# Log-linear gated attention, layer norms, then a two-step recurrent gated layer

A Trainium2 kernel in raw Bass, and a series of changes to it. Each change is traced through the code, then its result is given.

The kernel records one instruction list per engine in a Python loop over steps `s`, then replays the lists in `block.sync`, `block.tensor`, `block.vector`, `block.scalar` and `block.gpsimd`. The first phase takes 4096 tokens as 32 chunks of 128: `project` and `tokens` make queries, keys, values and gates per pair of chunks, `scores`, `weights` and `weigh` form the products inside a chunk, and `keys`, `inter` and `state` carry level states between chunks. The second phase turns the normalised rows with `turn_block`, runs two gate passes with `gates`, and finishes with `outputs`, `out_stats` and `out_norm`; its buffers reuse the first phase's SBUF space. Weights and activations for the large products are split into a high and a low part, multiplied three ways. Each `run` raises its engine's semaphore by one and returns the count as a token, which other engines, or the same one, await through `wait`.

## The inputs

The reference program's inputs, by name, type and shape:

~~~text
L0_attn_x: float32 [2, 2048, 256]
L0_attn_Wq: float32 [1024, 256]
L0_attn_Wk: float32 [1024, 256]
L0_attn_Wv: float32 [256, 256]
L0_attn_Wdl: float32 [192, 256]
L0_attn_Wdt: float32 [16, 256]
L0_attn_Wout: float32 [256, 256]
L0_attn_A_log: float32 [16]
L0_attn_dt_bias: float32 [16]
L0_attn_Lp: float32 [16, 12]
L0_attn_ln_g: float32 [256]
L0_attn_ln_b: float32 [256]
L0_ffn_wf: float32 [256, 256]
L0_ffn_uf: float32 [256, 256]
L0_ffn_bf: float32 [256]
L0_ffn_wi: float32 [256, 256]
L0_ffn_ui: float32 [256, 256]
L0_ffn_bi: float32 [256]
L0_ffn_wc: float32 [256, 256]
L0_ffn_uc: float32 [256, 256]
L0_ffn_bc: float32 [256]
L0_ffn_wo: float32 [256, 256]
L0_ffn_uo: float32 [256, 256]
L0_ffn_bo: float32 [256]
L0_ffn_in_c: float32 [256]
~~~

## The kernel

This version passes the check below.

~~~python
import numpy as np
import concourse.bass as bass
from concourse import mybir
from contextlib import ExitStack
P = 128
F32 = mybir.dt.float32
F32R = mybir.dt.float32r
ALU = mybir.AluOpType
ACT = mybir.ActivationFunctionType
AX = mybir.AxisListType
H = 16
LV = 12
NL = LV + 1
NT = 4096
NC = NT // P
CB = 16
NSG = NC // 2
NEG = -1.0e30
LN2_64 = 64.0 * float(np.log(2.0))
TINY = 2.0 ** -64
EPS = 1e-5
C_TRI, C_ONE, C_ID = 0, 128, 256
C_MC, C_MF, C_NC, C_NF, C_OWN, C_EPS = 384, 408, 488, 496, 512, 520
C_HALF, C_END = 521, 522
B_LP, B_BI, B_AL, B_G, B_B, B_BO = 0, 208, 416, 432, 688, 944
B_END = 1200
def heads_of(g):
    return [8 * (g // 2) + (g % 2) + 2 * i for i in range(4)]
class Engine:
    def __init__(self, name, sem):
        self.name, self.sem, self.count, self.todo, self.seen = name, sem, 0, [], {}
    def wait(self, *tokens):
        for sem, value in [t for t in tokens if t is not None]:
            if self.seen.get(sem.name, 0) < value:
                self.seen[sem.name] = value
                self.todo.append(lambda e, s=sem, v=value: e.wait_ge(s, v))
    def run(self, *instructions):
        for f in instructions[:-1]:
            self.todo.append(f)
        self.count += 1
        self.todo.append(lambda e, f=instructions[-1]: f(e).then_inc(self.sem, 1))
        return (self.sem, self.count)
    def weave(self, *jobs):
        most = max([len(ins) for _, ins in jobs] + [1])
        order = sorted(((n + 0.5) * most / len(ins), k, n) for k, (_, ins) in enumerate(jobs) for n in range(len(ins)))
        tokens = [None] * len(jobs)
        for _, k, n in order:
            waits, ins = jobs[k]
            if n == 0:
                self.wait(*waits)
            if n == len(ins) - 1:
                tokens[k] = self.run(ins[n])
            else:
                self.todo.append(ins[n])
        return tokens
    def replay(self, e):
        for f in self.todo:
            f(e)
def bc(ap, axis, n):
    shape = list(ap.shape)
    shape.insert(axis, n)
    return ap.unsqueeze(axis).broadcast_to(shape)
def program(nc, x, xT, wqk, wtok, wout, wffn, cst, bcv, fv, out):
    ctx = ExitStack()
    with ctx:
        def sb(name, shape, dt=F32):
            return ctx.enter_context(nc.sbuf_tensor(name, shape, dt))
        def sem(name):
            return ctx.enter_context(nc.semaphore(name))
        banks = [ctx.enter_context(nc.psum_tensor(f"bank{i}", [P, 512], F32)) for i in range(8)]
        PB, XB, YB, MB = banks[1:3], banks[3], banks[4:6], banks[6:8]
        xs = sb("xs", [P, NC, 256])
        wH, wL = [sb(n, [P, 2, 2048], F32R) for n in ("wH", "wL")]
        wtH, wtL = [sb(n, [P, 2, 464], F32R) for n in ("wtH", "wtL")]
        xt = [sb(f"xt{i}", [P, 2, 256]) for i in range(3)]
        wo = sb("wo", [P, 2, 256])
        cs = sb("cs", [P, C_END])
        bv = sb("bv", [P, B_END])
        fvs = sb("fvs", [P, 8])
        yf = sb("yf", [P, 256])
        yt = sb("yt", [P, 256])
        oo = sb("oo", [P, 256])
        nn = sb("nn", [P, 256])
        x1 = sb("x1", [P, 256])
        st1 = sb("st1", [P, 6])
        mv1 = sb("mv1", [P, 2])
        lr1 = sb("lr1", [P, 1])
        rs1 = sb("rs1", [P, 1])
        st2 = sb("st2", [P, 6])
        mv2 = sb("mv2", [P, 2])
        lr2 = sb("lr2", [P, 1])
        rs2 = sb("rs2", [P, 1])
        b0 = sb("b0", [P, 2, 3])
        c0H, c0L = [sb(n, [P, 2, 2], F32R) for n in ("c0H", "c0L")]
        mv3 = sb("mv3", [P, NC, 2])
        rs3 = sb("rs3", [P, NC])
        lr3 = sb("lr3", [P, NC])
        first = ExitStack()
        def sb(name, shape, dt=F32):
            return first.enter_context(nc.sbuf_tensor(name, shape, dt))
        xH, xL = [[sb(f"{n}{i}", [P, 2, 256], F32R) for i in range(2)] for n in ("xH", "xL")]
        QT = [sb(f"QT{i}", [P, 8, 256]) for i in range(2)]
        KT = [sb(f"KT{i}", [P, 8, 256]) for i in range(2)]
        Kt = sb("Kt", [P, 1024])
        V = [sb(f"V{i}", [P, 2, 256]) for i in range(3)]
        Vw = [sb(f"Vw{i}", [P, 2, 256]) for i in range(2)]
        pre = sb("pre", [P, 2, 208])
        t1 = sb("t1", [P, 2, 208])
        t2 = sb("t2", [P, 2, 208])
        t3 = sb("t3", [P, 2, 208])
        t4 = sb("t4", [P, 2, 208])
        t5 = sb("t5", [P, 2, 208])
        ll = sb("ll", [P, 2, 208])
        eA = sb("eA", [P, H])
        gg = sb("gg", [P, 2, H])
        cgt = sb("cgt", [P, 2, 2 * H])
        ncg = [sb(f"ncg{i}", [P, 2, H]) for i in range(2)]
        dcol = sb("dcol", [P, 2, H])
        dv = sb("dv", [P, 2, H])
        dec = [sb(f"dec{i}", [P, 2, 8]) for i in range(2)]
        coef = [sb(f"coef{i}", [P, 2, H, 4]) for i in range(2)]
        lfp = sb("lfp", [P, 1280])
        lcp = sb("lcp", [P, 384])
        Lf = [sb(f"Lf{i}", [P, H, 16]) for i in range(4)]
        Lc = [sb(f"Lc{i}", [P, H, 8]) for i in range(4)]
        X = [sb(f"X{i}", [P, 512]) for i in range(3)]
        E = [sb(f"E{i}", [P, 512]) for i in range(2)]
        W = [sb(f"W{i}", [P, 512]) for i in range(2)]
        S = sb("S", [P, 8, 4, 16])
        Sd = sb("Sd", [P, 8, 2, 64])
        zt = sb("zt", [P, 1024])
        zr = [sb(f"zr{i}", [P, 256]) for i in range(2)]
        first.close()
        def sb(name, shape, dt=F32):
            return ctx.enter_context(nc.sbuf_tensor(name, shape, dt))
        yH, yL = [[[sb(f"{n}{t}{i}", [P, 2, 512], F32R) for i in range(2)] for t in range(2)] for n in ("yH", "yL")]
        gb = [[sb(f"g{i}{n}", [P, 512]) for n in range(3)] for i in range(2)]
        c1 = [sb(f"c1{i}", [P, 2, 512]) for i in range(2)]
        c1H, c1L, c2H, c2L = [[sb(f"{n}{i}", [P, 2, 512], F32R) for i in range(2)] for n in ("c1H", "c1L", "c2H", "c2L")]
        cu = [sb(f"cu{i}", [P, 256]) for i in range(2)]
        hh = [sb(f"hh{i}", [P, 512]) for i in range(2)]
        st3 = sb("st3", [P, 4, 6])
        ident = cs[:, C_ID:C_ID + 128]
        PE = Engine("tensor", sem("s_pe"))
        DV = Engine("vector", sem("s_dve"))
        AC = Engine("scalar", sem("s_act"))
        GP = Engine("gpsimd", sem("s_pool"))
        SY = Engine("sync", sem("s_sync"))
        def load(name, *pairs):
            s = sem(name)
            for o, i in pairs:
                SY.todo.append(lambda e, o=o, i=i: e.dma_start(o, i).then_inc(s, 16))
            return (s, 16 * len(pairs))
        def kt(ap):
            return ap.rearrange("(k p) n -> p k n", p=P)
        l_cst = load("l_cst", (cs[:, :], cst), (bv[:, :], bcv), (fvs[:, :], fv))
        xv = x.rearrange("(n p) d -> p n d", p=P)
        l_x, l_xt = [], []
        def load_xt(sg):
            SY.wait(T.get(("split", sg - 3)))
            l_xt.append(load(f"l_xt{sg}", (xt[sg % 3][:, :, :], kt(xT)[:, :, 256 * sg:256 * sg + 256])))
        wt0, w0 = QT[0][:, :, :].rearrange("p m t -> p (m t)"), [QT[1], KT[1]]
        T = {}
        l_wt = load("l_wt", (wt0[:, 0:928].rearrange("p (k n) -> p k n", k=2), kt(wtok)))
        load_xt(0)
        w0v = [t[:, :, :].rearrange("p m t -> p (m t)") for t in w0]
        l_wq = [load(f"l_wq{i}", *[(w0v[k][:, 512 * i:512 * i + 512], kt(wqk)[:, k, 512 * i:512 * i + 512])
                                   for k in range(2)]) for i in (0, 2, 1, 3)]
        l_wq = [l_wq[i] for i in (0, 2, 1, 3)]
        load_xt(1)
        for sg in range(NSG):
            l_x.append(load(f"l_x{sg}", (xs[:, 2 * sg:2 * sg + 2, :], xv[:, 2 * sg:2 * sg + 2, :])))
            if sg == 0:
                l_wo = load("l_wo", (wo[:, :, :], kt(wout)))
        load_xt(2)
        free = {"Q0": None, "Q1": None, "Q2": None, "Q3": None, "Y0": None, "Y1": None, 0: None, 1: None}
        turn = [0]
        def misc():
            m = turn[0] % 2
            turn[0] += 1
            return m, MB[m], free[m]
        def mm(o, a, b, start=True, stop=True):
            return lambda e: e.matmul(o, a, b, start=start, stop=stop)
        def tr(o, i):
            return lambda e: e.transpose(o, i, ident)
        def act(o, i, f, **kw):
            return lambda e: e.activation(o, i, f, **kw)
        def tt(o, a, b, op):
            return lambda e: e.tensor_tensor(o, a, b, op)
        def ts(o, a, s1, s2, op0, op1=None):
            if op1 is None:
                return lambda e: e.tensor_scalar(o, a, s1, None, op0)
            return lambda e: e.tensor_scalar(o, a, s1, s2, op0, op1)
        def stt(o, a, s, b, op0, op1):
            return lambda e: e.scalar_tensor_tensor(out=o, in0=a, scalar=s, in1=b, op0=op0, op1=op1)
        def cp(o, i):
            return lambda e: e.tensor_copy(o, i)
        T["Sd0"] = GP.run(lambda e: e.memset(Sd[:, :, :, :], 0.0))
        AC.todo.append(lambda e: e.preload_act_table_set("natural_log_exp_and_others"))
        AC.wait(l_cst)
        T["eA"] = AC.run(act(eA[:, :], bv[:, B_AL:B_AL + H], ACT.Exp))
        def split(hi, lo, src, waits, low=GP):
            AC.wait(*waits)
            a = AC.run(act(hi, src, ACT.Copy))
            low.wait(a, *waits)
            return low.run(tt(lo, src, hi, ALU.subtract))
        def mm3(o, aH, aL, bH, bL, start=True, stop=True):
            return [mm(o, aH, bH, start, False), mm(o, aH, bL, False, False), mm(o, aL, bH, False, stop)]
        def split_x(sg):
            i = sg % 2
            T["split", sg] = split(xH[i][:, :, :], xL[i][:, :, :], xt[sg % 3][:, :, :],
                                   [l_xt[sg], T.get(("projected", sg - 2))], DV)
            if sg + 3 < NSG:
                load_xt(sg + 3)
        def split_wt():
            v = wt0[:, 0:928].rearrange("p (k n) -> p k n", k=2)
            T["wt"] = split(wtH[:, :, :], wtL[:, :, :], v, [l_wt], DV)
        def split_wq(i, low):
            c = slice(512 * i, 512 * i + 512)
            for k in range(2):
                T["wq", i] = split(wH[:, k, c], wL[:, k, c], w0v[k][:, c], [l_wq[i]], low)
        def project(sg, j):
            n = j % 4 if sg == 0 else 0
            b, Q, qb = sg % 2, banks[n], f"Q{n}"
            q = j % 2 == 0
            m0 = j if q else 8 + j - 1
            waits = [T["split", sg], T["wq", m0 // 4], free[qb]]
            ins = []
            for i in range(2):
                c = slice(128 * (m0 + i), 128 * (m0 + i) + 128)
                for k in range(2):
                    ins += mm3(Q[:, 256 * i:256 * i + 256], wH[:, k, c], wL[:, k, c], xH[b][:, k, :], xL[b][:, k, :],
                               k == 0, k == 1)
            done, = yield [(waits, ins)]
            if j == 7:
                T["projected", sg] = done
            src = Q[:, :].rearrange("p (m t) -> p m t", m=2)
            if q:
                AC.wait(done, T.get(("heads", sg - 2)), T["wq", 3] if sg else T["wt"])
                free[qb] = AC.run(act(QT[b][:, m0:m0 + 2, :], src, ACT.Copy, scale=0.125))
                T["QT", sg, j] = free[qb]
            else:
                AC.wait(done, T.get(("heads", sg - 2)), T["wq", 3] if sg else T["wt"])
                free[qb] = AC.run(act(KT[b][:, m0 - 8:m0 - 6, :], src, ACT.Copy))
                T["KT", sg, j] = free[qb]
        def tokens(sg, j):
            b = sg % 2
            if j not in (0, 3):
                yield []
            if j == 0:
                ms = [misc() for c in range(2)]
                dones = yield [([T["split", sg], T["wt"], wb], [
                    f for k in range(2) for f in mm3(
                        B[:, 0:464], xH[b][:, k, 128 * c:128 * c + 128], xL[b][:, k, 128 * c:128 * c + 128],
                        wtH[:, k, :], wtL[:, k, :], k == 0, k == 1)]) for c, (m, B, wb) in enumerate(ms)]
                for c, ((m, B, wb), done) in enumerate(zip(ms, dones)):
                    DV.wait(done, l_cst)
                    a = DV.run(tt(pre[:, c, :], B[:, 256:464], bv[:, B_LP:B_LP + 208], ALU.mult))
                    AC.wait(done, T.get(("wv", sg - 3)), a)
                    free[m] = AC.run(act(V[sg % 3][:, c, :], B[:, 0:256], ACT.Copy))
                T["V", sg], T["pre"] = free[m], a
            if j == 1:
                DV.wait(T["pre"])
                a = DV.run(tt(pre[:, :, :], pre[:, :, :], bc(bv[:, B_BI:B_BI + 208], 1, 2), ALU.add))
                DV.wait(a)
                a = DV.run(stt(t1[:, :, :], pre[:, :, :], -1.0, pre[:, :, :], ALU.mult, ALU.max))
                AC.wait(a)
                a = AC.run(act(t2[:, :, :], t1[:, :, :], ACT.Exp, scale=-1.0))
                T["u"] = a
                AC.wait(a)
                a = AC.run(act(t3[:, :, :], t2[:, :, :], ACT.Ln, bias=1.0))
                AC.wait(a)
                T["lw"] = AC.run(act(t4[:, :, :], t3[:, :, :], ACT.Exp, scale=-1.0))
            if j == 2:
                DV.wait(T["u"])
                a = DV.run(ts(t1[:, :, :], t2[:, :, :], 1.0, None, ALU.add))
                DV.wait(a)
                b1 = DV.run(stt(t5[:, :, :], t1[:, :, :], -1.0, t2[:, :, :], ALU.add, ALU.subtract))
                DV.wait(b1, T["lw"])
                a = DV.run(tt(t4[:, :, :], t4[:, :, :], t5[:, :, :], ALU.mult))
                DV.wait(a)
                a = DV.run(tt(t3[:, :, :], t3[:, :, :], t4[:, :, :], ALU.subtract))
                T["t3"] = a
            if j == 8:
                DV.wait(T["t3"])
                T["sp"] = DV.run(stt(t3[:, :, :], pre[:, :, :], 0.0, t3[:, :, :], ALU.max, ALU.add))
                sp4 = t3[:, :, :].rearrange("p c (h l) -> p c h l", l=NL)
                DV.wait(T["sp"], T["eA"])
                T["gg"] = DV.run(stt(gg[:, :, :], sp4[:, :, :, LV], -1.0, bc(eA[:, :], 1, 2), ALU.mult, ALU.mult))
                b1 = DV.run(ts(t1[:, :, :], t3[:, :, :], TINY, None, ALU.max))
                T["xm"] = DV.run(ts(t4[:, :, :], pre[:, :, :], LN2_64, 0.0, ALU.add, ALU.min))
                AC.wait(b1)
                T["ln"] = AC.run(act(t2[:, :, :], t1[:, :, :], ACT.Ln))
            if j == 3:
                m, B, wb = misc()
                g2 = gg[:, :, :].rearrange("p c h -> p (c h)")
                done, = yield [([T["gg"], l_cst, wb], [mm(B[:, 0:32], cs[:, C_TRI:C_TRI + 128], g2),
                                                      mm(B[:, 32:64], cs[:, C_ONE:C_ONE + 128], g2)])]
                DV.wait(done, T.get("cgt_used"))
                free[m] = T["cgt"] = DV.run(cp(cgt[:, :, :].rearrange("p a n -> p (a n)"), B[:, 0:64]))
            if j == 4:
                cg = cgt[:, 0, :].rearrange("p (c h) -> p c h", c=2)
                tot = cgt[:, 1, :].rearrange("p (c h) -> p c h", c=2)
                DV.wait(T["cgt"], T.get("ll_used"), T["ln"], T.get(("exp", sg - 2)), T.get("dcol_used"))
                T["ncg", sg] = DV.run(ts(ncg[b][:, :, :], cg, -1.0, None, ALU.mult))
                a1 = DV.run(tt(dcol[:, :, :], tot, cg, ALU.subtract))
                a = DV.run(tt(t2[:, :, :], t2[:, :, :], t4[:, :, :], ALU.add))
                DV.wait(a)
                cgc = cgt[:, 0, :]
                T["ll"] = DV.run(tt(ll[:, :, :].rearrange("p c (h l) -> p (c h) l", l=NL),
                                    t2[:, :, :].rearrange("p c (h l) -> p (c h) l", l=NL),
                                    bc(cgc, 2, NL), ALU.add))
                AC.wait(a1, T["cgt"], T["ll"], T.get(("state", sg - 2)), T.get(("inter", sg - 2)), T.get("dv_used"))
                a = AC.run(act(dv[:, :, :], dcol[:, :, :], ACT.Exp))
                T["dcol_used"] = T["dv"] = a
                AC.run(act(dec[b][0:64, :, :], cgt[0:64, 1, :].rearrange("p (c q e) -> p c q e", c=2, e=2)[:, :, :, 0],
                           ACT.Exp))
                T["dec", sg] = T["cgt_used"] = AC.run(
                    act(dec[b][64:128, :, :], cgt[64:128, 1, :].rearrange("p (c q e) -> p c q e", c=2, e=2)[:, :, :, 1],
                        ACT.Exp))
                T["coef", sg] = AC.run(
                    act(coef[b][:, :, :, :].rearrange("p c h b -> p (c h) b"),
                        ll[:, :, :].rearrange("p c (h l) -> p (c h) l", l=NL)[:, :, 8:12], ACT.Exp))
            if j in (5, 7):
                c = (j - 5) // 2
                l3 = ll[:, c, :].rearrange("p (h l) -> p h l", l=NL)
                GP.wait(T["ll"], l_cst, T.get("red"))
                a = GP.run(tt(lfp[:, :].rearrange("p (h s l) -> p h s l", h=H, s=16), bc(l3[:, :, 0:5], 2, 16),
                              bc(cs[:, C_MF:C_MF + 80].rearrange("p (s l) -> p s l", l=5), 1, H), ALU.mult))
                b1 = GP.run(tt(lcp[:, :].rearrange("p (h s l) -> p h s l", h=H, s=8), bc(l3[:, :, 5:8], 2, 8),
                               bc(cs[:, C_MC:C_MC + 24].rearrange("p (s l) -> p s l", l=3), 1, H), ALU.mult))
                T["prod"] = (a, b1)
                if c == 1:
                    T["ll_used"] = b1
                T["todo"] = (2 * sg + c, a, b1)
            if j == 5:
                DV.wait(T["dv"], T["V", sg], T.get(("state", sg - 2)))
                T["Vw", sg] = T["dv_used"] = DV.run(
                    tt(Vw[b][:, :, :].rearrange("p c (h d) -> p (c h) d", h=H),
                       V[sg % 3][:, :, :].rearrange("p c (h d) -> p (c h) d", h=H),
                       bc(dv[:, :, :].rearrange("p c h -> p (c h)"), 2, 16), ALU.mult))
        def reduce_levels(ci, a, b1):
            n = ci % 4
            DV.wait(a, b1, T.get(("xbuilt", ci - 4)))
            a = DV.run(lambda e: e.tensor_reduce(Lf[n][:, :, :], lfp[:, :].rearrange("p (h s l) -> p h s l", h=H, s=16),
                                                 AX.X, ALU.add))
            b1 = DV.run(lambda e: e.tensor_reduce(Lc[n][:, :, :], lcp[:, :].rearrange("p (h s l) -> p h s l", h=H, s=8),
                                                  AX.X, ALU.add))
            T["red"] = b1
            DV.wait(a, b1)
            DV.run(tt(Lf[n][:, :, :], Lf[n][:, :, :], bc(cs[:, C_NF:C_NF + 16], 1, H), ALU.add))
            T["L", ci] = DV.run(tt(Lc[n][:, :, :], Lc[n][:, :, :], bc(cs[:, C_NC:C_NC + 8], 1, H), ALU.add))
        def exponents(G):
            ci, g = G // 4, G % 4
            c, h0, i = ci % 2, heads_of(G % 4)[0], G % 3
            x4 = X[i][:, :].rearrange("p (h b s) -> p h b s", h=4, b=8)
            GP.wait(T["L", ci], T.get(("xt", G - 3)))
            a = GP.run(tt(x4, bc(Lf[ci % 4][:, h0:h0 + 7:2, :], 2, 8),
                          cs[:, C_OWN:C_OWN + 8].unsqueeze(1).unsqueeze(3).broadcast_to([P, 4, 8, 16]), ALU.mult))
            GP.wait(a)
            T["x", G] = GP.run(tt(x4, x4, bc(Lc[ci % 4][:, h0:h0 + 7:2, :], 3, 16), ALU.add))
            if g == 3:
                T["xbuilt", ci] = T["x", G]
        def qk_ready(sg):
            return [T["QT", sg, 6], T["KT", sg, 7]]
        def scores(G):
            ci, g, i = G // 4, G % 4, G % 2
            sg, c, b = ci // 2, ci % 2, (ci // 2) % 2
            hs = heads_of(g)
            r = 64 * (hs[0] % 2)
            PE.wait(T.get(("w", G - 2)), *qk_ready(sg))
            T["p", G] = PE.run(*[
                mm(PB[i][:, 128 * n:128 * n + 128], KT[b][r:r + 64, h // 2, 128 * c:128 * c + 128],
                   QT[b][r:r + 64, h // 2, 128 * c:128 * c + 128]) for n, h in enumerate(hs)])
            PE.wait(T["x", G], T.get(("e", G - 1)))
            T["xt", G] = PE.run(*[tr(XB[:, 128 * n:128 * n + 128], X[G % 3][:, 128 * n:128 * n + 128])
                                  for n in range(4)])
            AC.wait(T["xt", G], T["ncg", sg], T.get(("w", G - 2)))
            T["e", G] = AC.run(*[act(E[i][:, 128 * n:128 * n + 128], XB[:, 128 * n:128 * n + 128], ACT.Exp,
                                     bias=ncg[b][:, c, h:h + 1]) for n, h in enumerate(hs)])
            if c == 1 and g == 3:
                T["exp", sg] = T["e", G]
        def weights(G):
            i = G % 2
            DV.wait(T["p", G], T["e", G], T.get(("y", G - 2)))
            T["w", G] = DV.run(tt(W[i][:, :], PB[i][:, :], E[i][:, :], ALU.mult))
        def weigh(G):
            ci, g, i = G // 4, G % 4, G % 2
            sg, c, b = ci // 2, ci % 2, (ci // 2) % 2
            waits = [T["w", G], T["V", sg]]
            if g == 0:
                waits.append(free[f"Y{ci % 2}"])
            T["y", G], = yield [(waits, [mm(YB[ci % 2][:, 16 * h:16 * h + 16], W[i][:, 128 * n:128 * n + 128],
                                            V[sg % 3][:, c, 16 * h:16 * h + 16]) for n, h in enumerate(heads_of(g))])]
            if c == 1 and g == 3:
                T["wv", sg] = T["y", G]
        def keys(ci):
            sg, c, b = ci // 2, ci % 2, (ci // 2) % 2
            ms = [misc() for n in range(2)]
            dones = yield [(qk_ready(sg) + [w], [tr(B[:, 128 * q:128 * q + 128], KT[b][:, 4 * n + q, 128 * c:128 * c + 128])
                                                for q in range(4)]) for n, (m, B, w) in enumerate(ms)]
            for n, ((m, B, w), done) in enumerate(zip(ms, dones)):
                AC.wait(done, T.get("kt_used"))
                free[m] = AC.run(act(Kt[:, 512 * n:512 * n + 512], B[:, :], ACT.Copy))
            T["kt"] = free[m]
        def inter(ci):
            cc = ci % CB
            sg, c, b = ci // 2, ci % 2, (ci // 2) % 2
            nb = cc.bit_length()
            if nb == 0:
                return
            zs, ms, jobs = [], [], []
            for e2 in range(2):
                m, B, wb = misc()
                ms.append(m)
                jobs.append(([T["Sd"], wb], [
                    mm(B[:, 128 * p:128 * p + 32 * nb], QT[b][:, 4 * e2 + p, 128 * c:128 * c + 128],
                       Sd[:, 4 * e2 + p, :, 0:16 * nb]) for p in range(4)]))
            dones = yield jobs
            for e2, (m, done) in enumerate(zip(ms, dones)):
                B = MB[m]
                DV.wait(done, T["coef", sg], T.get("zr_done"))
                n = 8 * nb * 16
                for e in range(2):
                    zv = zt[:, n * e2:n * e2 + n].rearrange("p (q e n) -> p q e n", q=4, e=2)[:, :, e, :]
                    zsrc = B[:, :].rearrange("p (q n) -> p q n", q=4)[:, :, 16 * nb * e:16 * nb * e + 16 * nb]
                    free[m] = DV.run(tt(zv.rearrange("p q (b d) -> p q b d", d=16),
                                        zsrc.rearrange("p q (b d) -> p q b d", d=16),
                                        bc(coef[b][:, c, 8 * e2 + e:8 * e2 + 8:2, 0:nb], 3, 16), ALU.mult))
                zs.append(free[m])
            T["S_read"] = done
            if c == 1:
                T["inter", sg] = free[m]
            DV.wait(*zs, T.get(("yf", ci - 2)))
            T["zr", ci] = T["zr_done"] = DV.run(lambda e: e.tensor_reduce(
                zr[ci % 2][:, :].rearrange("p (h d) -> p h d", d=16),
                zt[:, 0:16 * nb * 16].rearrange("p (h b d) -> p h d b", h=H, d=16), AX.X, ALU.add))
        def state(ci):
            cc = ci % CB
            sg, c, b = ci // 2, ci % 2, (ci // 2) % 2
            if cc < CB - 1:
                nb, z = cc.bit_length(), ((cc + 1) & -(cc + 1)).bit_length() - 1
                m, B, wb = misc()
                done, = yield [([T["kt"], T["Vw", sg], wb],
                                [mm(B[:, 32 * p:32 * p + 32], Kt[:, 128 * p:128 * p + 128],
                                    Vw[b][:, c, 32 * p:32 * p + 32]) for p in range(8)])]
                T["kt_used"] = done
                DV.wait(T["dec", sg], T.get("Sd"), T.get("S"))
                a = None
                if nb:
                    s3 = S[:, :, 0:nb, :].rearrange("p q b d -> p q (b d)")
                    a = DV.run(tt(s3, s3, bc(dec[b][:, c, :], 2, 16 * nb), ALU.mult))
                DV.wait(done, a)
                for e2 in range(2):
                    r = slice(64 * e2, 64 * e2 + 64)
                    src = B[r, 0:256].rearrange("p (q n) -> p q n", q=8)[:, :, 16 * e2:16 * e2 + 16]
                    if z == 0:
                        a = DV.run(cp(S[r, :, 0, :], src))
                    else:
                        a = DV.run(tt(S[r, :, z, :], src, S[r, :, 0, :], ALU.add))
                free[m] = a
                for l in range(1, z):
                    DV.wait(a)
                    a = DV.run(tt(S[:, :, z, :], S[:, :, z, :], S[:, :, l, :], ALU.add))
                if z:
                    DV.wait(a)
                    a = DV.run(lambda e: e.memset(S[:, :, 0:z, :], 0.0))
                T["S"] = a
                AC.wait(a, T.get("S_read"), T["Sd0"])
                nx = (cc + 1).bit_length()
                for e2 in range(2):
                    r = slice(64 * e2, 64 * e2 + 64)
                    T["Sd"] = AC.run(act(Sd[r, :, e2, 0:16 * nx], S[r, :, 0:nx, :].rearrange("p q b d -> p q (b d)"),
                                         ACT.Copy))
                if c == 1:
                    T["state", sg] = a
            elif c == 1:
                T["state", sg] = T["S"]
        def gather(ci):
            cc = ci % CB
            DV.wait(T["y", 4 * ci + 3], T.get("yt_done"))
            if cc:
                DV.wait(T["zr", ci])
                T["yf", ci] = DV.run(tt(yf[:, :], YB[ci % 2][:, 0:256], zr[ci % 2][:, :], ALU.add))
            else:
                T["yf", ci] = DV.run(cp(yf[:, :], YB[ci % 2][:, 0:256]))
            free[f"Y{ci % 2}"] = T["yf", ci]
        def turn_y(ci):
            done, = yield [([free[f"Y{ci % 2}"], T["yf", ci]], [
                tr(YB[ci % 2][:, 128 * k:128 * k + 128], yf[:, 128 * k:128 * k + 128]) for k in range(2)])]
            T["yt_done"] = done
            AC.wait(done, T.get("op_done"))
            free[f"Y{ci % 2}"] = T["yt"] = AC.run(act(yt[:, :], YB[ci % 2][:, 0:256], ACT.Copy))
        def norm(o, i, st, mv, lr, rs, key, used):
            a = DV.run(lambda e: e.bn_stats(st[:, :], i))
            DV.wait(a, used)
            a = DV.run(lambda e: e.bn_aggr(mv[:, :], st[:, :]))
            GP.wait(a, l_cst)
            a = GP.run(tt(lr[:, :], mv[:, 1:2], cs[:, C_EPS:C_EPS + 1], ALU.add))
            GP.wait(a)
            T[key] = GP.run(tt(rs[:, :], lr[:, :], cs[:, C_HALF:C_HALF + 1], ALU.pow))
        def out_proj(ci):
            done, = yield [([free[f"Y{ci % 2}"], T["yt"], l_wo], [
                mm(YB[ci % 2][:, 0:256], yt[:, 128 * k:128 * k + 128], wo[:, k, :], start=(k == 0), stop=(k == 1)) for k in range(2)])]
            T["op_done"] = done
            DV.wait(done, l_x[ci // 2])
            free[f"Y{ci % 2}"] = DV.run(tt(oo[:, :], YB[ci % 2][:, 0:256], xs[:, ci, :], ALU.add))
            DV.wait(free[f"Y{ci % 2}"])
            norm(None, oo[:, :], st1, mv1, lr1, rs1, "rs1", None)
        def normalise(ci):
            DV.wait(T["rs1"], T.get("nn_used"))
            a = DV.run(ts(nn[:, :], oo[:, :], mv1[:, 0:1], rs1[:, 0:1], ALU.subtract, ALU.mult))
            GP.wait(a, l_x[ci // 2], T.get("x1_used"))
            a = GP.run(tt(nn[:, :], nn[:, :], bv[:, B_G:B_G + 256], ALU.mult))
            GP.wait(a)
            a = GP.run(tt(nn[:, :], nn[:, :], bv[:, B_B:B_B + 256], ALU.add))
            GP.wait(a)
            T["x1"] = T["nn_used"] = GP.run(tt(x1[:, :], nn[:, :], xs[:, ci, :], ALU.add))
        def outer_stats(ci):
            DV.wait(T["x1"])
            norm(None, x1[:, :], st2, mv2, lr2, rs2, "rs2", None)
        def outer_norm(ci):
            DV.wait(T["rs2"])
            T["x2", ci] = T["x1_used"] = DV.run(
                ts(xs[:, ci, :], x1[:, :], mv2[:, 0:1], rs2[:, 0:1], ALU.subtract, ALU.mult))
        def together(parts):
            jobs = [next(p, None) for p in parts]
            tokens = PE.weave(*[q for js in jobs for q in js or []])
            for p, js in zip(parts, jobs):
                if js is not None:
                    mine, tokens = tokens[:len(js)], tokens[len(js):]
                    try:
                        p.send(mine)
                    except StopIteration:
                        pass
        tail = {5: gather, 9: normalise, 10: outer_stats, 12: outer_norm}
        turned = {7: turn_y, 8: out_proj}
        WF, WI, WC, UF, UI, UC, WO, UO = range(8)
        ring = [banks[0:3], [banks[3], banks[6], banks[7]]]
        bank_free = [[None] * 3, [None] * 3]
        c0 = fvs[:, 6:8]
        ov = out.rearrange("(t n p) d -> p t n d", t=2, p=P)
        s_out = sem("s_out")
        def wcol(n, mt=None):
            return slice(256 * n + 128 * mt, 256 * n + 128 * mt + 128) if mt is not None else slice(256 * n, 256 * n + 256)
        def load_ffn(n):
            SY.wait(T["split", NSG - 1], T.get(("wf", n - 3)))
            T["l_wf", n] = load(f"l_wf{n}", (xt[n % 3][:, :, :], wffn.rearrange("(k p) w n -> p k w n", p=P)[:, :, n, :]))
        def split_ffn(n):
            T["wf", n] = split(wH[:, :, wcol(n)], wL[:, :, wcol(n)], xt[n % 3][:, :, :],
                               [T["l_wf", n], T["projected", NSG - 1]])
        def first_bias():
            bank_free[0] = [free["Q0"], T["w", 4 * NC - 2], T["w", 4 * NC - 1]]
            bank_free[1] = [T["e", 4 * NC - 1], free[0], free[1]]
            over = [(e.sem, e.count) for e in (PE, DV, AC, GP)]
            for e in (PE, DV, AC, GP):
                e.wait(*over)
            a = split(c0H[:, :, :], c0L[:, :, :], bc(c0, 2, 2), [l_cst])
            PE.wait(bank_free[0][0], T["wf", 7], a)
            B = banks[0]
            ins = []
            for mt in range(2):
                for n in range(3):
                    for k in range(2):
                        o = 6 * mt + 2 * n
                        c = wcol(UF + n, mt)
                        ins += mm3(B[:, o:o + 2], wH[:, k, c], wL[:, k, c], c0H[:, k, :], c0L[:, k, :], k == 0, k == 1)
            done = PE.run(*ins)
            DV.wait(done)
            bank_free[0][0] = T["b0"] = DV.run(tt(b0[:, :, :].rearrange("p m n -> p (m n)"), B[:, 0:12:2], fvs[:, 0:6],
                                                  ALU.add))
        def turn_block(blk, t):
            i = blk % 2
            for k in range(2):
                PE.wait(free[f"Y{k}"], *[T["x2", 16 * t + 4 * blk + q] for q in range(4)])
                done = PE.run(*[tr(banks[4 + k][:, 128 * q:128 * q + 128],
                                   xs[:, 16 * t + 4 * blk + q, 128 * k:128 * k + 128]) for q in range(4)])
                T["y", t, blk] = free[f"Y{k}"] = split(yH[t][i][:, k, :], yL[t][i][:, k, :], banks[4 + k][:, :],
                                                       [done, T.get(("out", blk - 2))], DV)
        def gates(blk, t, mt):
            i, y = mt, blk % 2
            res = []
            for n in range(3):
                PE.wait(bank_free[i][n], T["y", t, blk])
                ops = [(wH[:, k, wcol(WF + n, mt)], wL[:, k, wcol(WF + n, mt)], yH[t][y][:, k, :], yL[t][y][:, k, :])
                       for k in range(2)]
                if t:
                    ops += [(wH[:, k, wcol(UF + n, mt)], wL[:, k, wcol(UF + n, mt)], c1H[y][:, k, :], c1L[y][:, k, :])
                            for k in range(2)]
                ins = [f for q, o in enumerate(ops) for f in mm3(ring[i][n][:, :], *o, q == 0, q == len(ops) - 1)]
                if t:
                    PE.todo += ins[:6]
                    PE.wait(T["c1", blk, 0], T["c1", blk, 1])
                    ins = ins[6:]
                done = PE.run(*ins)
                AC.wait(done, T["b0"], T.get(("cell", i)))
                bias = fvs[:, 3 * mt + n:3 * mt + n + 1] if t else b0[:, mt, n:n + 1]
                bank_free[i][n] = AC.run(act(gb[i][n][:, :], ring[i][n][:, :], ACT.Tanh if n == 2 else ACT.Sigmoid,
                                             bias=bias))
                res.append(bank_free[i][n])
            DV.wait(*res)
            a = DV.run(tt(gb[i][1][:, :], gb[i][1][:, :], gb[i][2][:, :], ALU.mult))
            if t == 0:
                DV.wait(a, T.get(("gates1", blk - 2)), T.get(("c1", blk - 2, mt)))
                a = T["cell", i] = DV.run(stt(c1[y][:, mt, :], gb[i][0][:, :], c0[:, mt:mt + 1], gb[i][1][:, :],
                                              ALU.mult, ALU.add))
                T["c1", blk, mt] = split(c1H[y][:, mt, :], c1L[y][:, mt, :], c1[y][:, mt, :],
                                         [a, T.get(("gates1", blk - 2))])
            else:
                a1 = DV.run(tt(gb[i][0][:, :], gb[i][0][:, :], c1[y][:, mt, :], ALU.mult))
                DV.wait(a, a1)
                a = DV.run(tt(gb[i][1][:, :], gb[i][0][:, :], gb[i][1][:, :], ALU.add))
                T["cell", i] = T["c2", blk, mt] = split(c2H[y][:, mt, :], c2L[y][:, mt, :], gb[i][1][:, :],
                                                        [a, T.get(("out", blk - 2))])
                T["gates1", blk] = done
        def outputs(blk, q, slots):
            tt_ = 4 * blk + q
            i = tt_ % 2
            y = blk % 2
            c = slice(128 * q, 128 * q + 128)
            (Ba, fa), (Bb, fb) = [(s[0], s[1]) for s in slots]
            PE.wait(fa(), T["c2", blk, 0], T["c2", blk, 1])
            done = PE.run(*[f for k in range(2) for f in mm3(Ba[:, 0:256], c2H[y][:, k, c], c2L[y][:, k, c],
                                                             wH[:, k, wcol(UO)], wL[:, k, wcol(UO)], k == 0, k == 1)])
            DV.wait(done, T.get(("cu", i)))
            a0 = DV.run(tt(cu[i][:, :], Ba[:, 0:256], bv[:, B_BO:B_BO + 256], ALU.add))
            slots[0][2](a0)
            PE.wait(fb())
            done = PE.run(*[f for t in range(2) for k in range(2) for f in mm3(
                Bb[:, 256 * t:256 * t + 256], yH[t][y][:, k, c], yL[t][y][:, k, c],
                wH[:, k, wcol(WO)], wL[:, k, wcol(WO)], k == 0, k == 1)])
            h3 = hh[i][:, :].rearrange("p (t n) -> p t n", t=2)
            DV.wait(done, a0, T.get(("hh", i)))
            T["cu", i] = DV.run(tt(h3, Bb[:, :].rearrange("p (t n) -> p t n", t=2), bc(cu[i][:, :], 1, 2), ALU.add))
            slots[1][2](T["cu", i])
            AC.wait(T["cu", i])
            a = AC.run(act(hh[i][:, :], hh[i][:, :], ACT.Tanh))
            GP.wait(a)
            dst = xs[:, tt_:tt_ + 17:16, :]
            T["hh", i] = GP.run(tt(dst, dst, h3, ALU.add))
            T["out", blk] = done
        def out_stats(tt_):
            i = tt_ % 2
            DV.wait(T["hh", i])
            s2 = [DV.run(lambda e, t=t: e.bn_stats(st3[:, 2 * i + t, :], xs[:, tt_ + 16 * t, :])) for t in range(2)]
            DV.wait(*s2)
            for t in range(2):
                a = DV.run(lambda e, t=t: e.bn_aggr(mv3[:, tt_ + 16 * t, :], st3[:, 2 * i + t, :]))
            GP.wait(a)
            two = slice(tt_, tt_ + 17, 16)
            a = GP.run(tt(lr3[:, two], mv3[:, two, 1], cs[:, C_EPS:C_EPS + 1].broadcast_to([P, 2]), ALU.add))
            GP.wait(a)
            T["rs3", tt_] = GP.run(tt(rs3[:, two], lr3[:, two], cs[:, C_HALF:C_HALF + 1].broadcast_to([P, 2]), ALU.pow))
        def out_norm(tt_):
            DV.wait(T["rs3", tt_])
            for t in range(2):
                n = tt_ + 16 * t
                a = DV.run(ts(xs[:, n, :], xs[:, n, :], mv3[:, n, 0:1], rs3[:, n:n + 1], ALU.subtract, ALU.mult))
            SY.wait(a)
            SY.todo.append(lambda e: e.dma_start(ov[:, :, tt_, :], xs[:, tt_:tt_ + 17:16, :]).then_inc(s_out, 16))
        def output_stage(n):
            if 0 <= n < 16:
                if n < 12:
                    slots = [(banks[4 + y], lambda y=y: free[f"Y{y}"], lambda v, y=y: free.__setitem__(f"Y{y}", v))
                             for y in range(2)]
                else:
                    i = n % 2
                    slots = [(ring[i][y], lambda y=y, i=i: bank_free[i][y],
                              lambda v, y=y, i=i: bank_free[i].__setitem__(y, v)) for y in range(2)]
                outputs(n // 4, n % 4, slots)
            if 0 <= n - 1 < 16:
                out_stats(n - 1)
            if 0 <= n - 2 < 16:
                out_norm(n - 2)
        units = [("t", 0, 0), ("t", 0, 1), ("g", 0, 0, 0), ("g", 0, 0, 1)]
        n = 0
        for blk in range(4):
            tiles = [("o", n + k) for k in range(4)] if blk else [None] * 4
            n += 4 if blk else 0
            nxt = blk + 1 if blk < 3 else None
            units += [u for u in (tiles[0], ("g", blk, 1, 0), tiles[1], tiles[2], tiles[3],
                                  nxt and ("t", nxt, 0), ("g", blk, 1, 1), nxt and ("t", nxt, 1),
                                  nxt and ("g", nxt, 0, 0), nxt and ("g", nxt, 0, 1)) if u]
        while n < 18:
            units.append(("o", n))
            n += 1
        def unit():
            u = units.pop(0)
            if u[0] == "g":
                gates(*u[1:])
            elif u[0] == "t":
                turn_block(*u[1:])
            else:
                output_stage(u[1])
        NG = 4 * NC
        token_steps = [(11, 7), (0, 0), (0, 1), (1, 2), (3, 8), (4, 3), (5, 4), (6, 5)]
        split_wt()
        for s in range(-17, NG + 13):
            sg, j = (s + 9) // 8, (s + 9) % 8
            if 0 <= s - 1 < NG:
                weights(s - 1)
            products = T.pop("todo", None)
            if 0 <= s < NG:
                scores(s)
                if s % 8 == 7:
                    T["heads", s // 8] = T["p", s]
            parts = []
            if 1 <= sg < NSG:
                parts.append(project(sg, j))
            if s in (-12, -11, -10, -8):
                n = (-12, -11, -10, -8).index(s)
                parts += [project(0, 2 * n + k) for k in range(2)]
            if s % 8 == 7 and (s + 17) // 8 < NSG:
                split_x((s + 17) // 8)
            if s in (-15, -14):
                split_wq(2 * (s + 15), DV)
            if s == -11:
                split_wq(1, GP)
                split_wq(3, GP)
            if 0 <= s - NG + 10 < 8:
                load_ffn(s - NG + 10)
            if 0 <= s - NG + 8 < 8:
                split_ffn(s - NG + 8)
            if s == NG + 2:
                first_bias()
            if s >= NG + 3:
                unit()
            if 0 <= s < NG and s % 4 < 3:
                parts.append([keys, inter, state][s % 4](s // 4))
            if 0 <= s - 2 < NG:
                parts.append(weigh(s - 2))
            if 0 <= s + 2 < NG:
                exponents(s + 2)
            for d, f in turned.items():
                if s - d >= 0 and (s - d) % 4 == 0 and (s - d) // 4 < NC:
                    parts.append(f((s - d) // 4))
            for d, j in token_steps:
                if (s + 13 - d) % 8 == 0 and 0 <= (s + 13 - d) // 8 < NSG:
                    parts.append(tokens((s + 13 - d) // 8, j))
            together(parts)
            for d, f in tail.items():
                if s - d >= 0 and (s - d) % 4 == 0 and (s - d) // 4 < NC:
                    f((s - d) // 4)
            if products:
                reduce_levels(*products)
        while units:
            unit()
        SY.wait((s_out, 16 * 16))
        block = ctx.enter_context(nc.Block())
        @block.sync
        def _(e):
            SY.replay(e)
        @block.tensor
        def _(e):
            PE.replay(e)
        @block.vector
        def _(e):
            DV.replay(e)
        @block.scalar
        def _(e):
            AC.replay(e)
        @block.gpsimd
        def _(e):
            GP.replay(e)
def constants():
    c = np.zeros((P, C_END), np.float32)
    t = np.arange(P)
    c[:, C_TRI:C_TRI + 128] = t[:, None] <= t[None, :]
    c[:, C_ONE:C_ONE + 128] = 1.0
    c[:, C_ID:C_ID + 128] = np.eye(P)
    def level(a, b):
        v = a ^ b
        return int(v).bit_length()
    for p in range(P):
        for b in range(8):
            k = p // 16
            if b < k:
                c[p, C_MC + 3 * b + level(k, b) - 1] = 1.0
            if b > k:
                c[p, C_NC + b] = NEG
            if b == k:
                c[p, C_OWN + b] = 1.0
        for s in range(16):
            if s <= p % 16:
                c[p, C_MF + 5 * s + level(p % 16, s)] = 1.0
            else:
                c[p, C_NF + s] = NEG
    c[:, C_EPS] = EPS
    c[:, C_HALF] = -0.5
    return c
def kernel(**a):
    import concourse.bacc as bacc
    from concourse.bass_utils import run_bass_kernel_spmd
    a = {k: np.asarray(v) for k, v in a.items()}
    f = {k.replace("L0_attn_", "").replace("L0_ffn_", "f_"): v for k, v in a.items()}
    x = np.ascontiguousarray(f["x"].reshape(NT, 256))
    dlt = np.concatenate([f["Wdl"].reshape(H, LV, 256), f["Wdt"].reshape(H, 1, 256)], 1).reshape(H * NL, 256)
    lp = np.concatenate([f["Lp"], np.ones((H, 1), np.float32)], 1).reshape(-1)
    bi = np.concatenate([np.zeros((H, LV), np.float32), f["dt_bias"].reshape(H, 1)], 1).reshape(-1)
    row = np.concatenate([lp, bi, f["A_log"], f["ln_g"], f["ln_b"], f["f_bo"]])
    fv = np.concatenate([np.stack([f["f_bf"], f["f_bi"], f["f_bc"]], 1).reshape(2, P, 3).transpose(1, 0, 2).reshape(P, 6),
                         f["f_in_c"].reshape(2, P).T], 1)
    data = {
        "x": x,
        "xT": x.T,
        "wqk": np.concatenate([f["Wq"], f["Wk"]], 0).T,
        "wtok": np.concatenate([f["Wv"], dlt], 0).T,
        "wout": f["Wout"].T,
        "wffn": np.stack([f["f_" + n].T for n in ("wf", "wi", "wc", "uf", "ui", "uc", "wo", "uo")], 1),
        "cst": constants(),
        "bcv": np.broadcast_to(row, (P, B_END)),
        "fv": fv,
    }
    data = {k: np.ascontiguousarray(v) for k, v in data.items()}
    nc = bacc.Bacc("TRN2", target_bir_lowering=False, num_devices=1)
    aps = [nc.dram_tensor("in_" + k, v.shape, F32, kind="ExternalInput").ap() for k, v in data.items()]
    aps.append(nc.dram_tensor("out_0", (NT, 256), F32, kind="ExternalOutput").ap())
    program(nc, *aps)
    r = run_bass_kernel_spmd(nc, [{"in_" + k: v for k, v in data.items()}], core_ids=[0])
    return r.results[0]["out_0"].reshape(2, 2048, 256)
~~~

## The check

Each version is built for the chip and then run in the instruction-level simulator with its race detector on. The run must end, and the outputs must be finite and agree with the reference within bounds. A version can fail by a data race (a PSUM bank conflict among them), a semaphore race, a deadlock, NaN or inf, wrong values, a read of memory that it has not written, or a refusal by the build. The simulator fills memory that was never written with NaN and refuses most reads of bytes that still belong to an earlier tile.

## Change 1, to the kernel above

~~~diff
--- before.py
+++ after.py
@@ -215,10 +215,10 @@
         def split_wt():
             v = wt0[:, 0:928].rearrange("p (k n) -> p k n", k=2)
             T["wt"] = split(wtH[:, :, :], wtL[:, :, :], v, [l_wt], DV)
-        def split_wq(i, low):
+        def split_wq(i):
             c = slice(512 * i, 512 * i + 512)
             for k in range(2):
-                T["wq", i] = split(wH[:, k, c], wL[:, k, c], w0v[k][:, c], [l_wq[i]], low)
+                T["wq", i] = split(wH[:, k, c], wL[:, k, c], w0v[k][:, c], [l_wq[i]], DV)
         def project(sg, j):
             n = j % 4 if sg == 0 else 0
             b, Q, qb = sg % 2, banks[n], f"Q{n}"
@@ -254,11 +254,10 @@
                         B[:, 0:464], xH[b][:, k, 128 * c:128 * c + 128], xL[b][:, k, 128 * c:128 * c + 128],
                         wtH[:, k, :], wtL[:, k, :], k == 0, k == 1)]) for c, (m, B, wb) in enumerate(ms)]
                 for c, ((m, B, wb), done) in enumerate(zip(ms, dones)):
-                    DV.wait(done, l_cst)
-                    a = DV.run(tt(pre[:, c, :], B[:, 256:464], bv[:, B_LP:B_LP + 208], ALU.mult))
-                    AC.wait(done, T.get(("wv", sg - 3)), a)
-                    free[m] = AC.run(act(V[sg % 3][:, c, :], B[:, 0:256], ACT.Copy))
-                T["V", sg], T["pre"] = free[m], a
+                    DV.wait(done, l_cst, T.get(("wv", sg - 3)), T.get("ll_used"))
+                    DV.run(cp(V[sg % 3][:, c, :], B[:, 0:256]))
+                    free[m] = DV.run(tt(pre[:, c, :], B[:, 256:464], bv[:, B_LP:B_LP + 208], ALU.mult))
+                T["V", sg] = T["pre"] = free[m]
             if j == 1:
                 DV.wait(T["pre"])
                 a = DV.run(tt(pre[:, :, :], pre[:, :, :], bc(bv[:, B_BI:B_BI + 208], 1, 2), ALU.add))
@@ -280,9 +279,7 @@
                 a = DV.run(tt(t4[:, :, :], t4[:, :, :], t5[:, :, :], ALU.mult))
                 DV.wait(a)
                 a = DV.run(tt(t3[:, :, :], t3[:, :, :], t4[:, :, :], ALU.subtract))
-                T["t3"] = a
-            if j == 8:
-                DV.wait(T["t3"])
+                DV.wait(a)
                 T["sp"] = DV.run(stt(t3[:, :, :], pre[:, :, :], 0.0, t3[:, :, :], ALU.max, ALU.add))
                 sp4 = t3[:, :, :].rearrange("p c (h l) -> p c h l", l=NL)
                 DV.wait(T["sp"], T["eA"])
@@ -707,16 +704,12 @@
             parts = []
             if 1 <= sg < NSG:
                 parts.append(project(sg, j))
-            if s in (-12, -11, -10, -8):
-                n = (-12, -11, -10, -8).index(s)
-                parts += [project(0, 2 * n + k) for k in range(2)]
+            if -13 <= s < -9:
+                parts += [project(0, 2 * (s + 13) + k) for k in range(2)]
             if s % 8 == 7 and (s + 17) // 8 < NSG:
                 split_x((s + 17) // 8)
-            if s in (-15, -14):
-                split_wq(2 * (s + 15), DV)
-            if s == -11:
-                split_wq(1, GP)
-                split_wq(3, GP)
+            if s in (-15, -14, -12, -11):
+                split_wq({-15: 0, -14: 2, -12: 1, -11: 3}[s])
             if 0 <= s - NG + 10 < 8:
                 load_ffn(s - NG + 10)
             if 0 <= s - NG + 8 < 8:
~~~

This change moves the gpsimd `wL` splits of `split_wq` and the `V` copy to the vector engine, folds token step 8 into step 2, and respaces the opening `split_wq` and `project` calls. Two things are to be checked: whether every `T["wq", m0 // 4]` that `project(0, j)` looks up is already set, and whether the waits before the `V[sg % 3]` copy and on `free[m]` cover all users of both buffers.

`project(0, j)` is a generator, so its lookup happens in `together(parts)`, after that step's `split_wq`. At `s = -13` and -12, `j = 0..3` give `m0 = 0, 8, 2, 10`, so `m0 // 4` is 0 or 2, stored at -15 and -14. At -11 and -10, `j = 4..7` give `m0 = 4, 12, 6, 14`, so 1 or 3, stored at -12 and -11. Every key exists, and its vector count covers both `k` halves.

`V[sg % 3]` is read by `weigh` on the tensor engine and by the `Vw` product. The copy stands at step `8*sg - 13`; `T["wv", sg - 3]` was stored at `8*sg - 15` by that group's last `weigh`. The even chunk's `state` matmuls, with an earlier tensor count, waited for `T["Vw", sg]` of their group, so one wait covers both readers.

The bank's two readers, `cp` and the `pre` product, both run on the vector engine. `free[m]` is the second one's count, reached only when both have finished, and the bank's next user on the tensor engine waits for it, as `wb` or, in `keys`, as `w`. `T["V", sg]` likewise covers both chunk copies.

Verdict: it passes the check.

Result: the version passed the check.

## Change 2, to the kernel above

~~~diff
--- before.py
+++ after.py
@@ -91,7 +91,7 @@
         lr2 = sb("lr2", [P, 1])
         rs2 = sb("rs2", [P, 1])
         b0 = sb("b0", [P, 2, 3])
-        c0H, c0L = [sb(n, [P, 2, 2], F32R) for n in ("c0H", "c0L")]
+        c0H, c0L = [sb(n, [P, 2, 128], F32R) for n in ("c0H", "c0L")]
         mv3 = sb("mv3", [P, NC, 2])
         rs3 = sb("rs3", [P, NC])
         lr3 = sb("lr3", [P, NC])
@@ -552,23 +552,27 @@
         def first_bias():
             bank_free[0] = [free["Q0"], T["w", 4 * NC - 2], T["w", 4 * NC - 1]]
             bank_free[1] = [T["e", 4 * NC - 1], free[0], free[1]]
-            over = [(e.sem, e.count) for e in (PE, DV, AC, GP)]
+            over = [T["y", 4 * NC - 1], T["yf", NC - 1], T["e", 4 * NC - 1], T["x", 4 * NC - 1]]
             for e in (PE, DV, AC, GP):
                 e.wait(*over)
-            a = split(c0H[:, :, :], c0L[:, :, :], bc(c0, 2, 2), [l_cst])
-            PE.wait(bank_free[0][0], T["wf", 7], a)
-            B = banks[0]
-            ins = []
-            for mt in range(2):
-                for n in range(3):
-                    for k in range(2):
-                        o = 6 * mt + 2 * n
-                        c = wcol(UF + n, mt)
-                        ins += mm3(B[:, o:o + 2], wH[:, k, c], wL[:, k, c], c0H[:, k, :], c0L[:, k, :], k == 0, k == 1)
-            done = PE.run(*ins)
-            DV.wait(done)
-            bank_free[0][0] = T["b0"] = DV.run(tt(b0[:, :, :].rearrange("p m n -> p (m n)"), B[:, 0:12:2], fvs[:, 0:6],
-                                                  ALU.add))
+            PE.wait(*bank_free[0], T["wf", 7], T["c0"])
+            for B, c in ((banks[0][:, :], slice(256 * UF, 256 * UF + 512)), (banks[1][:, 0:256], wcol(UC))):
+                done = PE.run(*[f for k in range(2) for f in mm3(B, c0H[:, k, :], c0L[:, k, :], wH[:, k, c],
+                                                                 wL[:, k, c], k == 0, k == 1)])
+            DV.wait(done, l_cst)
+            d0, d1 = hh[0][:, :].rearrange("p (n t) -> p n t", t=128), cu[0][:, :].rearrange("p (n t) -> p n t", t=128)
+            bank_free[0][0] = DV.run(tt(d0, banks[0][:, :].rearrange("p (n t) -> p n t", t=128), bc(ident, 1, 4),
+                                        ALU.mult))
+            a = bank_free[0][1] = DV.run(tt(d1, banks[1][:, 0:256].rearrange("p (n t) -> p n t", t=128),
+                                            bc(ident, 1, 2), ALU.mult))
+            bv0 = b0[:, :, :].rearrange("p m n -> p n m")
+            DV.wait(a)
+            DV.run(lambda e: e.tensor_reduce(bv0[:, 0:2, :], d0.rearrange("p (n m) t -> p n m t", m=2), AX.X, ALU.add))
+            a = DV.run(lambda e: e.tensor_reduce(bv0[:, 2:3, :], d1.rearrange("p (n m) t -> p n m t", m=2), AX.X,
+                                                 ALU.add))
+            DV.wait(a)
+            b0f = b0[:, :, :].rearrange("p m n -> p (m n)")
+            T["b0"] = DV.run(tt(b0f, b0f, fvs[:, 0:6], ALU.add))
         def turn_block(blk, t):
             i = blk % 2
             for k in range(2):
@@ -678,9 +682,11 @@
             tiles = [("o", n + k) for k in range(4)] if blk else [None] * 4
             n += 4 if blk else 0
             nxt = blk + 1 if blk < 3 else None
-            units += [u for u in (tiles[0], ("g", blk, 1, 0), tiles[1], tiles[2], tiles[3],
-                                  nxt and ("t", nxt, 0), ("g", blk, 1, 1), nxt and ("t", nxt, 1),
-                                  nxt and ("g", nxt, 0, 0), nxt and ("g", nxt, 0, 1)) if u]
+            if nxt:
+                units += [u for u in (tiles[0], tiles[1], ("g", blk, 1, 0), tiles[2], tiles[3], ("t", nxt, 0),
+                                      ("g", blk, 1, 1), ("t", nxt, 1), ("g", nxt, 0, 0), ("g", nxt, 0, 1)) if u]
+            else:
+                units += [tiles[0], tiles[1], ("g", blk, 1, 0), ("g", blk, 1, 1), tiles[2], tiles[3]]
         while n < 18:
             units.append(("o", n))
             n += 1
@@ -721,8 +727,12 @@
                 load_ffn(s - NG + 10)
             if 0 <= s - NG + 8 < 8:
                 split_ffn(s - NG + 8)
+            if s == NG - 4:
+                T["c0"] = split(c0H[:, :, :], c0L[:, :, :], bc(c0, 2, 128), [l_cst])
             if s == NG + 2:
                 first_bias()
+                unit()
+                unit()
             if s >= NG + 3:
                 unit()
             if 0 <= s < NG and s % 4 < 3:
@@ -735,8 +745,11 @@
                 if s - d >= 0 and (s - d) % 4 == 0 and (s - d) // 4 < NC:
                     parts.append(f((s - d) // 4))
             for d, j in token_steps:
-                if (s + 13 - d) % 8 == 0 and 0 <= (s + 13 - d) // 8 < NSG:
-                    parts.append(tokens((s + 13 - d) // 8, j))
+                n = s + 13 - d
+                if n + 2 == 8 and d <= 4:
+                    parts.append(tokens(1, j))
+                elif n % 8 == 0 and 0 <= n // 8 < NSG and not (n == 8 and d <= 4):
+                    parts.append(tokens(n // 8, j))
             together(parts)
             for d, f in tail.items():
                 if s - d >= 0 and (s - d) % 4 == 0 and (s - d) // 4 < NC:
~~~

This change computes `b0` from a 128-wide `c0H`/`c0L` through a diagonal reduction, narrows the `over` waits, and reorders units and early token steps. Two things are to be checked: whether the four tokens in `over` cover every last use of memory that the second-phase buffers overlay, and whether `tokens(1, j)`, run two steps earlier, overwrites `pre`, `t2`, `gg` and `cgt` only after their last readers.

Buffers opened after `first.close()` reuse first-phase space. The tensor engine's last touch there is `weigh(127)` at `s = 129`, giving `T["y", 127]`; the vector engine's is `gather(31)` in that step's tail, reading `zr`. The scalar engine's is the `E` write of `scores(127)`, and gpsimd's the `X` write of `exponents(127)`. Those are the four tokens of `over`, all stored before `s = 130`, and all four engines wait for all of them. Later attention work uses lasting buffers such as `yf` and `yt`.

`tokens(1, 0)` and `tokens(1, 1)` now stand at -7, step 8 at -4, step 3 at -3. Group 0's step 4 ran at -8: the vector engine awaited `T["cgt"]`, past every `pre` read, then issued the last `t2` read, `T["ll"]`. The scalar write of `t2` waits for a later vector count. The matmuls reading `gg` were awaited at -9. The `cgt` copy waits for `T["cgt_used"]`, before which the scalar engine had awaited `T["ll"]`.

In `first_bias`, 128 stationary columns fill 128 partitions, and 512 fp32 columns fill one bank exactly.

Verdict: it passes the check.

Result: the version passed the check.

## Change 3, on top of change 2

~~~diff
--- before.py
+++ after.py
@@ -91,7 +91,7 @@
         lr2 = sb("lr2", [P, 1])
         rs2 = sb("rs2", [P, 1])
         b0 = sb("b0", [P, 2, 3])
-        c0H, c0L = [sb(n, [P, 2, 128], F32R) for n in ("c0H", "c0L")]
+        c0H, c0L = [sb(n, [P, 2, 2], F32R) for n in ("c0H", "c0L")]
         mv3 = sb("mv3", [P, NC, 2])
         rs3 = sb("rs3", [P, NC])
         lr3 = sb("lr3", [P, NC])
~~~

This change declares `c0H` and `c0L` with two columns per half instead of 128, and alters nothing else. Two things are to be checked: whether the split that sets `T["c0"]` from `bc(c0, 2, 128)` has matching source and destination shapes, and whether the `first_bias` matmuls with `c0H[:, k, :]` as stationary operand write every partition of `banks[0]` and `banks[1]` that the diagonal products read.

`T["c0"]` is set by a split of `bc(c0, 2, 128)`, 256 elements per partition, into `c0H[:, :, :]` and `c0L[:, :, :]`, which now hold 2 x 2 = 4. Source and destination disagree, on the scalar engine for the high part and on gpsimd for the low part. These instructions are only recorded at `s == NG - 4`; they are issued when `@block.scalar` and `@block.gpsimd` replay their lists, after `@block.sync`, `@block.tensor` and `@block.vector`.

The tensor list holds the `first_bias` matmuls. The Trainium skill, "TensorE: Matmul & The Clock Gate", gives a matmul as `lhsT.T @ rhs`, so the stationary operand's columns become the output's partitions. `c0H[:, k, :]` has 128 rows and two columns, and the moving slice `wH[:, k, c]` has 512 columns, so the product has two partitions of 512. The output is `banks[0][:, :]`, with 128 partitions.

The diagonal products with `bc(ident, 1, 4)` read all 128 of them, of which such a product would supply two. The first of the 12 matmuls already has disagreeing shapes, and it is met before the split because the tensor list is replayed before the scalar and gpsimd lists.

Verdict: the build refuses it.

Result: the version was refused by the build.

~~~text
AssertionError: matmul output partition dimension mismatch: expected 2 (lhsT free dimension), but got 128
  line 766, in program: @block.tensor
  line 768, in _: PE.replay(e)
  line 58, in replay: f(e)
  line 183, in <lambda>: return lambda e: e.matmul(o, a, b, start=start, stop=stop)
~~~
